# A change to a kernel

A Trainium2 kernel in raw Bass. Each change is traced through the code before it is run; then its result is given, and at the end why.

## The inputs

From the reference program:

~~~python
kernel_name = 'mk_recurrent_d1_jaxref_r8_78c6a6'
~~~

The reference program's inputs, by name, type and shape:

~~~text
L0_attn_h: float32 [4, 512, 128]
L0_attn_Wq: float32 [128, 1024]
L0_attn_Wk: float32 [128, 1024]
L0_attn_Wv: float32 [128, 1024]
L0_attn_Wo: float32 [1024, 128]
L0_attn_gamma: float32 [128]
L0_attn_beta: float32 [128]
L0_ffn_router_w: float32 [8, 128]
L0_ffn_gate_w: float32 [8, 352, 128]
L0_ffn_up_w: float32 [8, 352, 128]
L0_ffn_down_w: float32 [8, 128, 352]
~~~

## The kernel

This version passes the check below. Parts that the changes do not touch are left out, as marked.

~~~python
from contextlib import ExitStack
import concourse.bass as bass
from concourse import mybir
F32 = mybir.dt.float32
F32R = mybir.dt.float32r
I32, U32 = mybir.dt.int32, mybir.dt.uint32
ALU = mybir.AluOpType
ACT = mybir.ActivationFunctionType
AX_X = mybir.AxisListType.X
P = 128
D = 128
BATCH, SEQ = 4, 512
TOKENS = BATCH * SEQ
TILES = TOKENS // P
BT = SEQ // P
GROUPS = TILES // BT
HEADS, DH = 16, 64
PAIRS = HEADS // 2
UNITS = BATCH * PAIRS
SCALE = 1.0 / DH ** 0.5
LN_EPS = 1e-5
EXPERTS, INTER = 8, 352
STEPS = 4
CHOICES = 2
PICKS = CHOICES * TOKENS
SLOTS = (PICKS + (P - 1) * EXPERTS) // P + 1
ROW = D + 2
CHUNKS = [128, 128, 96]
NC = len(CHUNKS)
A, B = 0, 1
def program(nc, x_in, wqkv_in, wo_in, gamma_in, beta_in, router_in, gate_up_in, down_in, out):
    ctx = ExitStack()
    with ctx:
        def sb(name, shape, dt=F32):
            return ctx.enter_context(nc.sbuf_tensor(name, shape, dt))
        def sem(name):
            return ctx.enter_context(nc.semaphore(name))
# ... lines 38 to 43 left out
        xnT = tokens_t[:, 0:TOKENS]
        x_unit = tokens_t[:, TOKENS:].rearrange("p (s t) -> p s t", s=2)
        ident = sb("ident", [P, P])
        gamma = sb("gamma", [P, D])
        beta = sb("beta", [P, D])
# ... lines 49 to 55 left out
        router = sb("router", [D, EXPERTS])
# ... lines 57 to 62 left out
        before = sb("before", [P, P])
# ... lines 64 to 79 left out
        down = sb("down", [P, EXPERTS, NC, D])
        down_flat = down[:].rearrange("p e c d -> p (e c d)")
        rows = sb("rows", [P, 4, D])
        rows_meta = sb("rows_meta", [P, SLOTS, 2])
# ... lines 84 to 87 left out
        wqkv = sb("wqkv", [D, PAIRS, 3, P])
        wqk_split = sb("wqk_split", [D, PAIRS, 2, 2, P], F32R)
        wo = sb("wo", [P, PAIRS, D])
        wo_flat = wo[:].rearrange("p a d -> p (a d)")
        w_unit = sb("w_unit", [D, 2, 2, 2, P], F32R)
        q_hi = sb("q_hi", [P, SEQ], F32R)
        q_lo = sb("q_lo", [P, SEQ], F32R)
        k_hi = sb("k_hi", [P, SEQ], F32R)
        k_lo = sb("k_lo", [P, SEQ], F32R)
        q_stack = sb("q_stack", [P, 2, 2, SEQ], F32R)
        k_hi_stack = sb("k_hi_stack", [P, 2, 2, SEQ], F32R)
        k_lo_stack = sb("k_lo_stack", [P, 2, 2, SEQ], F32R)
# ... lines 100 to 109 left out
        up_w = tokens_t[:, 0:EXPERTS * INTER]
        late = sb("late", [P, 2 * 2 * BT * SEQ])
        probsT = late[:].rearrange("p (s h j i) -> p s h j i", s=2, h=2, j=BT)
        blank = late[:, 0:SLOTS * ROW].rearrange("p (i c) -> p i c", c=ROW)
        picked = late[:, 0:TILES * CHOICES * D].rearrange("p (t k d) -> p t k d", k=CHOICES, d=D)
        attnT = sb("attnT", [P, SEQ])
        bank = [ctx.enter_context(nc.psum_tensor(f"bank{i}", [P, SEQ], F32)) for i in range(3)]
        score = ctx.enter_context(nc.psum_tensor("score", [P, BT, SEQ], F32))
        extra = ctx.enter_context(nc.psum_tensor("extra", [P, SEQ], F32))
        misc = [bank[0], bank[1]]
        tr_bank = [bank[2], extra]
        logits_bank, order_bank = bank[2], extra
# ... lines 122 to 125 left out
        sorted_rows = nc.dram_tensor("sorted_rows", [SLOTS * P, ROW], F32).ap()
        results = nc.dram_tensor("results", [PICKS + SLOTS * P, D], F32).ap()
        x_loaded = [sem(f"x_loaded{g}") for g in range(GROUPS)]
        router_loaded, const_loaded, wqkv_loaded, wo_loaded = sem("router_loaded"), sem("const_loaded"), sem("wqkv_loaded"), sem("wo_loaded")
        gate_up_loaded, down_loaded, meta_loaded = sem("gate_up_loaded"), sem("down_loaded"), sem("meta_loaded")
        rows_loaded = [sem(f"rows_loaded{s}") for s in range(4)]
        returned = [sem(f"returned{s}") for s in range(4)]
# ... lines 133 to 135 left out
        xnT_ready, xnT_hi_ready, xnT_f32_ready, xnT_lo_ready = sem("xnT_ready"), sem("xnT_hi_ready"), sem("xnT_f32_ready"), sem("xnT_lo_ready")
        logits_ready, shifted_ready, router_exp_ready, route_step = sem("logits_ready"), sem("shifted_ready"), sem("router_exp_ready"), sem("route_step")
        wqk_hi_ready, wqk_lo_ready = sem("wqk_hi_ready"), sem("wqk_lo_ready")
# ... lines 139 to 141 left out
        blank_step, blank_ready, blank_moved, scattered, staged_ready = sem("blank_step"), sem("blank_ready"), sem("blank_moved"), sem("scattered"), sem("staged_ready")
# ... lines 143 to 145 left out
        product_ready, result_ready, index_ready = sem("product_ready"), sem("result_ready"), sem("index_ready")
        z_copied, summed_ready, gate_silu_ready = sem("z_copied"), sem("summed_ready"), sem("gate_silu_ready")
        unit_loaded = [sem("unit_loaded0"), sem("unit_loaded1")]
        stack_loaded = [sem("stack_loaded0"), sem("stack_loaded1")]
        q_ready, k_ready, v_ready = sem("q_ready"), sem("k_ready"), sem("v_ready")
        q_hi_ready, q_lo_ready, k_hi_ready, k_lo_ready, v_copied = (
            sem("q_hi_ready"), sem("q_lo_ready"), sem("k_hi_ready"), sem("k_lo_ready"), sem("v_copied"))
# ... lines 153 to 160 left out
        def group(t, g):
            return t[:, bass.ds(g * BT, BT), :] if not isinstance(g, int) else t[:, g * BT:(g + 1) * BT, :]
        def cols(t, g, n):
            return t[:, bass.ds(g * n, n)] if not isinstance(g, int) else t[:, g * n:(g + 1) * n]
        def columns(t, at, n):
            return t[:, bass.ds(at, n)] if not isinstance(at, int) else t[:, at:at + n]
        def spread(t, n):
            return t.unsqueeze(2).to_broadcast([t.shape[0], t.shape[1], n])
# ... lines 169 to 177 left out
        def over_tiles(eng, body):
            for s in range(4):
                body(s, s, 0)
            with eng.Fori(1, SLOTS // 4 - 1) as j:
                for s in range(4):
                    body(4 * j + s, s, j)
            for s in range(4):
                body(SLOTS - 4 + s, s, SLOTS // 4 - 1)
        def is_first(u):
            return isinstance(u, int) and u == 0
        def from_unit(u, n):
            return not isinstance(u, int) or u >= n
        def is_last(u, n):
            return isinstance(u, int) and u == n - 1
        @block.sync
        def _(sp):
            for g in range(GROUPS):
                sp.dma_start(group(x, g), group(x_in, g)).then_inc(x_loaded[g], 16)
            sp.dma_start(router[:], router_in).then_inc(router_loaded, 16)
            sp.dma_start(wqkv[:], wqkv_in).then_inc(wqkv_loaded, 16)
            sp.wait_ge(blank_ready, 1)
            sp.dma_start(sorted_rows.rearrange("(i p) c -> p i c", p=P), blank).then_inc(blank_moved, 16)
            sp.dma_start(wo[:], wo_in).then_inc(wo_loaded, 16)
            for c in range(NC):
                sp.dma_start(down[0:CHUNKS[c], :, c, :], down_in.rearrange("(e i) d -> i e d", e=EXPERTS)
                             [c * P:c * P + CHUNKS[c], :, :]).then_inc(down_loaded, 16)
            sp.dma_start(gamma[:], gamma_in.partition_broadcast(P)).then_inc(const_loaded, 16)
            sp.dma_start(beta[:], beta_in.partition_broadcast(P)).then_inc(const_loaded, 16)
            def load_unit(u, slot):
                b, pair = u // PAIRS, u % PAIRS
                if isinstance(u, int):
                    w_src, x_src = wqk_split[:, pair], xnT[:, b * SEQ:(b + 1) * SEQ]
                else:
                    w_src = wqk_split[:, bass.ds(pair, 1)].rearrange("p o a s c -> p (o a) s c")
                    x_src = xnT[:, bass.ds(b * SEQ, SEQ)]
                if not isinstance(u, int) or u >= 2:
                    sp.wait_ge(v_ready, u - 1)
                sp.dma_start(w_unit[:, slot].bitcast(F32), w_src.bitcast(F32)).then_inc(unit_loaded[slot], 16)
                sp.dma_start(x_unit[:, slot, :], x_src).then_inc(unit_loaded[slot], 16)
            def stack_unit(u, slot):
                for ready, src, stacks in ((q_hi_ready, q_hi, [q_stack[0:DH, slot]]),
                                           (q_lo_ready, q_lo, [q_stack[DH:P, slot]]),
                                           (k_hi_ready, k_hi, [k_hi_stack[0:DH, slot], k_hi_stack[DH:P, slot]]),
                                           (k_lo_ready, k_lo, [k_lo_stack[0:DH, slot], k_lo_stack[DH:P, slot]])):
                    sp.wait_ge(ready, u + 1)
                    for dst in stacks:
                        for h in (A, B):
                            sp.dma_start(dst[:, h, :].bitcast(F32), src[h * DH:(h + 1) * DH, :].bitcast(F32)).then_inc(stack_loaded[slot], 16)
            sp.wait_ge(wqk_lo_ready, 1)
            sp.wait_ge(xnT_f32_ready, GROUPS)
            load_unit(0, 0)
            load_unit(1, 1)
            stack_unit(0, 0)
            stack_unit(1, 1)
            with sp.Fori(0, UNITS // 2 - 1) as i:
                load_unit(2 * i + 2, 0)
                stack_unit(2 * i + 2, 0)
                load_unit(2 * i + 3, 1)
                stack_unit(2 * i + 3, 1)
            sp.wait_ge(v_ready, UNITS)
            for part, w in ((0, gate_w), (1, up_w)):
                sp.dma_start(w.rearrange("p (e n) -> p e n", e=EXPERTS), gate_up_in.rearrange("e p n -> p e n")[:, :, part * INTER:(part + 1) * INTER])\
                    .then_inc(gate_up_loaded, 16)
            sp.wait_ge(scattered, 16 * (PICKS // P))
            def load_rows(i, s, j):
                if from_unit(i, 4):
                    sp.wait_ge(rows_t_ready, i - 3)
                src = sorted_rows[i * P:(i + 1) * P, 0:D] if isinstance(i, int) else sorted_rows[bass.ds(i * P, P), 0:D]
                sp.dma_start(rows[:, s, :], src).then_inc(rows_loaded[s], 16)
                if is_last(i, 4):
                    sp.dma_start(rows_meta[:], sorted_rows.rearrange("(i p) c -> p i c", p=P)[:, :, D:ROW])\
                        .then_inc(meta_loaded, 16)
            over_tiles(sp, load_rows)
            for s in range(4):
                sp.wait_ge(returned[s], 16 * (SLOTS // 4))
            by_token = results[0:PICKS, :].rearrange("(t p k) d -> p t k d", p=P, k=CHOICES)
            for g in range(GROUPS):
                sp.dma_start(picked[:, g * BT:(g + 1) * BT], by_token[:, g * BT:(g + 1) * BT]).then_inc(picked_loaded[g], 16)
            for g in range(GROUPS):
                sp.wait_ge(fin_ready, g + 1)
                sp.dma_start(group(out, g), group(z, g)).then_inc(stored, 16)
            sp.wait_ge(stored, 16 * GROUPS)
        @block.gpsimd
        def _(pool):
# ... lines 262 to 271 left out
            for e in range(EXPERTS):
                nc.gpsimd.memset(rank[:, :, e], float(EXPERTS - e)).then_inc(consts_ready, 1)
            nc.gpsimd.memset(ones[:], 1.0).then_inc(order_consts, 1)
            pool.wait_ge(order_consts, 1)
            nc.gpsimd.affine_select(out=before[:], in_=ones[:], compare_op=ALU.is_gt, fill=0.0,
                                    base=0, pattern=[[1, P]], channel_multiplier=-1).then_inc(order_consts, 1)
            nc.gpsimd.iota(order_int[:, 0:TILES], pattern=[[P, TILES]], base=0, channel_multiplier=0).then_inc(order_consts, 1)
            nc.gpsimd.iota(order_int[:, TILES:], pattern=[[1, SLOTS]], base=0, channel_multiplier=0).then_inc(order_consts, 1)
            nc.gpsimd.iota(meta[:, :, :, 0].bitcast(U32), pattern=[[CHOICES * P, TILES], [1, CHOICES]], base=0,
                           channel_multiplier=CHOICES).then_inc(order_consts, 1)
            pool.wait_ge(order_consts, 4)
            nc.gpsimd.tensor_copy(order[:], order_int[:]).then_inc(order_float, 1)
            nc.gpsimd.memset(blank, 0.0).then_inc(blank_step, 1)
            pool.wait_ge(blank_step, 1)
            nc.gpsimd.iota(blank[:, :, D].bitcast(U32), pattern=[[P, SLOTS]], base=PICKS, channel_multiplier=1)\
                .then_inc(blank_ready, 1)
            def normalise(n, kind, half):
                pool.wait_ge(inv_ready, n + 1)
                pool.sem_inc(pool_turn, 1)
                for it in (2 * half, 2 * half + 1):
                    nc.gpsimd.tensor_scalar(probs[:, kind, it, :], probs[:, kind, it, :],
                                            inv_sum[:, kind, it:it + 1], 1.0, ALU.mult, ALU.mult)\
                        .then_inc(probs_ready, 1)
            def scatter_tokens(t, k):
                u = CHOICES * t + k
                nc.gpsimd.tensor_copy(staged[:, 0:D], xn[:, bass.ds(t, 1), :].rearrange("p o d -> p (o d)"))\
                    .then_inc(staged_ready, 1)
                nc.gpsimd.tensor_copy(staged[:, D:ROW], meta[:, bass.ds(t, 1), k, :].rearrange("p o c -> p (o c)"))\
                    .then_inc(staged_ready, 1)
                nc.gpsimd.tensor_copy(staged_position[:], position_int[:, bass.ds(u, 1)]).then_inc(staged_ready, 1)
                pool.wait_ge(staged_ready, 3 * (u + 1))
                pool.sem_inc(pool_turn, 1)
                nc.gpsimd.indirect_dma_start(out=sorted_rows, out_offset=bass.IndirectOffsetOnAxis(ap=staged_position[:], axis=0),
                                             in_=staged[:], in_offset=None, bounds_check=SLOTS * P - 1)\
                    .then_inc(scattered, 16)
            with pool.Fori(0, TILES) as t:
                for k in range(CHOICES):
                    n = STEPS * (CHOICES * t + k)
                    normalise(n, A, 0)
                    normalise(n + 1, A, 1)
                    pool.wait_ge(positions_ready, 1)
                    pool.wait_ge(blank_moved, 16)
                    scatter_tokens(t, k)
                    normalise(n + 2, B, 0)
                    normalise(n + 3, B, 1)
                    pool.wait_ge(scattered, 16 * (CHOICES * t + k + 1))
                    pool.sem_inc(pool_turn, 1)
            def return_rows(i, s, j):
                if s == 0 and not isinstance(i, int):
                    pool.wait_ge(fin_var_ready, j)
                    pool.sem_inc(pool_turn, 1)
                    nc.gpsimd.tensor_tensor(rstd[:, 0:2], var_eps[:, 0:2], minus_half[:, 0:2], ALU.pow)\
# ... lines 324 to 329 left out
                if is_first(i):
                    pool.wait_ge(meta_loaded, 16)
                nc.gpsimd.tensor_copy(rows_index[:, s:s + 1], index.bitcast(U32)).then_inc(index_ready, 1)
                pool.wait_ge(index_ready, i + 1)
                pool.wait_ge(result_ready, i + 1)
                pool.sem_inc(pool_turn, 1)
                nc.gpsimd.indirect_dma_start(out=results, out_offset=bass.IndirectOffsetOnAxis(ap=rows_index[:, s:s + 1], axis=0),
                                             in_=result[:, s, :], in_offset=None, bounds_check=PICKS + SLOTS * P - 1)\
                    .then_inc(returned[s], 16)
            over_tiles(pool, return_rows)
        @block.scalar
        def _(act):
            for g in range(GROUPS):
                act.wait_ge(xnT_ready, g + 1)
                nc.scalar.activation(cols(xnT_hi, g, SEQ), score[:, g, :], ACT.Copy).then_inc(xnT_hi_ready, 1)
                nc.scalar.activation(cols(xnT, g, SEQ), score[:, g, :], ACT.Copy).then_inc(xnT_f32_ready, 1)
            act.wait_ge(wqkv_loaded, 16)
            nc.scalar.activation(wqk_split[:, :, :, 0, :], wqkv[:, :, 0:2, :], ACT.Copy).then_inc(wqk_hi_ready, 1)
            def copy_hi(u, ready, b, hi, hi_ready):
                act.wait_ge(ready, u + 1)
                nc.scalar.activation(hi[:], misc[b][:], ACT.Copy).then_inc(hi_ready, 1)
            def exps(n, kind, half):
                act.wait_ge(bias_ready, n + 1)
                if from_unit(n, STEPS):
                    act.wait_ge(probsT_ready, 2 * (n - STEPS + 1))
                for it in (2 * half, 2 * half + 1):
                    nc.scalar.activation(probs[:, kind, it, :], score[:, it, :], ACT.Exp,
                                         bias=exp_bias[:, kind, it:it + 1], scale=SCALE,
                                         accum_out=exp_sum[:, kind, it:it + 1]).then_inc(exp_ready, 1)
            def copy_probsT(n, u, slot, kind, half):
                if kind == A and half == 0 and from_unit(u, 2):
                    act.wait_ge(attn_ready, u - 1)
                it = 2 * half
                act.wait_ge(probsT_ready, 2 * n + 1)
                nc.scalar.activation(probsT[:, slot, kind, :, it * P:(it + 1) * P],
                                     tr_bank[0][:].rearrange("p (j i) -> p j i", i=P), ACT.Copy)\
                    .then_inc(copied_by_act, 1)
            def copy_attn(u, slot):
                act.wait_ge(attn_ready, u + 1)
                nc.scalar.activation(attnT[:], misc[PV_BANK[slot]][:], ACT.Copy).then_inc(attn_copied, 1)
            copy_hi(0, q_ready, Q_BANK[0], q_hi, q_hi_ready)
            copy_hi(0, k_ready, K_BANK[0], k_hi, k_hi_ready)
            act.wait_ge(shifted_ready, 1)
            nc.scalar.activation(prob[:], left[:], ACT.Exp).then_inc(router_exp_ready, 1)
            def unit(u, slot, turn):
                nxt, n = 1 - slot, STEPS * u
                if from_unit(u, 2):
                    copy_attn(u - 2, slot)
                if not is_last(u, UNITS):
                    act.wait_ge(stack_loaded[slot], 16 * STACK_DMAS * (turn + 1))
                    copy_hi(u + 1, q_ready, Q_BANK[nxt], q_hi, q_hi_ready)
                exps(n, A, 0)
                if from_unit(u, 1):
                    copy_probsT(n - 2, u - 1, nxt, B, 0)
                if not is_last(u, UNITS):
                    copy_hi(u + 1, k_ready, K_BANK[nxt], k_hi, k_hi_ready)
                if from_unit(u, 1):
                    copy_probsT(n - 1, u - 1, nxt, B, 1)
                exps(n + 1, A, 1)
                if is_first(u):
                    act.wait_ge(blank_moved, 16)
                    nc.scalar.activation(z[:], xn[:], ACT.Copy).then_inc(z_copied, 1)
                copy_probsT(n, u, slot, A, 0)
                exps(n + 2, B, 0)
                copy_probsT(n + 1, u, slot, A, 1)
                exps(n + 3, B, 1)
# ... lines 396 to 419 left out
        def _(dve):
            def scale_group(g):
                dve.wait_ge(rstd_ready, g + 1)
                for t in range(BT):
                    tile = g * BT + t
                    last = nc.vector.tensor_scalar(xn[:, tile, :], x[:, tile, :], first_mean_var[:, g, t, 0:1],
                                                   first_rstd[:, tile:tile + 1], ALU.subtract, ALU.mult)
                last.then_inc(xn_ready, 1)
            for g in range(GROUPS):
                dve.wait_ge(x_loaded[g], 16)
                for t in range(BT):
                    last = nc.vector.bn_stats(stats[:, t, :], x[:, g * BT + t, :])
                last.then_inc(stat_step, 1)
                dve.wait_ge(stat_step, 2 * g + 1)
                for t in range(BT):
                    last = nc.vector.bn_aggr(first_mean_var[:, g, t, :], stats[:, t, :])
                last.then_inc(stat_step, 1)
                dve.wait_ge(stat_step, 2 * g + 2)
                if g >= 1:
                    dve.wait_ge(rstd_ready, g)
                nc.vector.tensor_scalar(var_eps[:], first_mean_var[:, g, :, 1], 1.0, LN_EPS, ALU.mult, ALU.add)\
                    .then_inc(var_ready, 1)
                if g >= 1:
                    scale_group(g - 1)
            scale_group(GROUPS - 1)
            for g in range(GROUPS):
                dve.wait_ge(xnT_f32_ready, g + 1)
                nc.vector.tensor_tensor(cols(xnT_lo, g, SEQ), score[:, g, :], cols(xnT_hi, g, SEQ).bitcast(F32),
                                        ALU.subtract).then_inc(xnT_lo_ready, 1)
            dve.wait_ge(wqk_hi_ready, 1)
            nc.vector.tensor_tensor(wqk_split[:, :, :, 1, :], wqkv[:, :, 0:2, :],
                                    wqk_split[:, :, :, 0, :].bitcast(F32), ALU.subtract).then_inc(wqk_lo_ready, 1)
            step = [0]
            def link(instruction):
                step[0] += 1
                instruction.then_inc(route_step, 1)
                dve.wait_ge(route_step, step[0])
            lg = logits_bank[:, 0:TILES * EXPERTS].rearrange("p (t e) -> p t e", e=EXPERTS)
            dve.wait_ge(logits_ready, 1)
            link(nc.vector.reduce_max(best[:], lg, AX_X))
            nc.vector.tensor_tensor(left[:], lg, spread(best[:], EXPERTS), ALU.subtract).then_inc(shifted_ready, 1)
            def pick(values, out):
                link(nc.vector.reduce_max(best[:], values, AX_X))
                link(nc.vector.tensor_tensor(eq[:], values, spread(best[:], EXPERTS), ALU.is_equal))
                link(nc.vector.tensor_tensor(eq[:], eq[:], rank[:], ALU.mult))
                link(nc.vector.reduce_max(best[:], eq[:], AX_X))
                link(nc.vector.tensor_tensor(out, eq[:], spread(best[:], EXPERTS), ALU.is_equal))
# ... lines 467 to 512 left out
                link(nc.vector.reduce_sum(expert_of[:], above[:], AX_X))
                nc.vector.tensor_scalar(expert_int[:], expert_of[:], float(EXPERTS - 1), None, ALU.min)\
                    .then_inc(experts_ready, 1)
            def copy_lo(u, ready_hi, hi, lo, lo_ready, b):
                dve.wait_ge(ready_hi, u + 1)
                nc.vector.tensor_tensor(lo[:], misc[b][:], hi[:].bitcast(F32), ALU.subtract).then_inc(lo_ready, 1)
            def maxima(n, kind, half):
                its = slice(2 * half, 2 * half + 2)
                dve.wait_ge(scores_ready, 2 * (n + 1))
                nc.vector.reduce_max(row_max[:, kind, its], score[:, its, :], AX_X).then_inc(max_ready, 1)
                dve.wait_ge(max_ready, n + 1)
                nc.vector.tensor_scalar(exp_bias[:, kind, its], row_max[:, kind, its], -SCALE, None, ALU.mult)\
                    .then_inc(bias_ready, 1)
            def inverse(n, kind, half):
                its = slice(2 * half, 2 * half + 2)
                dve.wait_ge(exp_ready, 2 * (n + 1))
                nc.vector.reciprocal(inv_sum[:, kind, its], exp_sum[:, kind, its]).then_inc(inv_ready, 1)
            def copy_v(u, slot):
                dve.wait_ge(v_ready, u + 1)
                nc.vector.tensor_copy(v_unit[:, slot].rearrange("p t c -> p (t c)"), misc[V_BANK[slot]][:])\
                    .then_inc(v_copied, 1)
            def copy_probsT(n, u, slot, kind, half):
                if kind == A and half == 0 and from_unit(u, 2):
                    dve.wait_ge(attn_ready, u - 1)
                it = 2 * half + 1
                dve.wait_ge(probsT_ready, 2 * n + 2)
                nc.vector.tensor_copy(probsT[:, slot, kind, :, it * P:(it + 1) * P],
                                      tr_bank[1][:].rearrange("p (j i) -> p j i", i=P)).then_inc(copied_by_dve, 1)
            def add_proj(u, slot):
                dve.wait_ge(proj_ready, u + 1)
                to = group(z, u // PAIRS)
                nc.vector.tensor_tensor(to, misc[PROJ_BANK[slot]][:].rearrange("p (t d) -> p t d", d=D), to, ALU.add)\
                    .then_inc(proj_added, 1)
            copy_lo(0, q_hi_ready, q_hi, q_lo, q_lo_ready, Q_BANK[0])
            copy_lo(0, k_hi_ready, k_hi, k_lo, k_lo_ready, K_BANK[0])
            route()
            def unit(u, slot, turn):
                nxt, n = 1 - slot, STEPS * u
                if from_unit(u, 1):
                    inverse(n - 1, B, 1)
                maxima(n, A, 0)
                if not is_last(u, UNITS):
                    copy_lo(u + 1, q_hi_ready, q_hi, q_lo, q_lo_ready, Q_BANK[nxt])
                if from_unit(u, 1):
                    copy_probsT(n - 2, u - 1, nxt, B, 0)
                inverse(n, A, 0)
                maxima(n + 1, A, 1)
                if not is_last(u, UNITS):
                    copy_lo(u + 1, k_hi_ready, k_hi, k_lo, k_lo_ready, K_BANK[nxt])
                if is_first(u):
                    sort()
                copy_v(u, slot)
                if from_unit(u, 1):
                    copy_probsT(n - 1, u - 1, nxt, B, 1)
                inverse(n + 1, A, 1)
                maxima(n + 2, B, 0)
                if from_unit(u, 2):
                    add_proj(u - 2, slot)
                if is_first(u):
                    dve.wait_ge(z_copied, 1)
                copy_probsT(n, u, slot, A, 0)
                inverse(n + 2, B, 0)
                maxima(n + 3, B, 1)
                copy_probsT(n + 1, u, slot, A, 1)
# ... lines 577 to 663 left out
        def _(pe):
            def split_matmul(dst, w_hi, w_lo, m_hi, m_lo):
                nc.tensor.matmul(dst, w_hi, m_hi, start=True, stop=False)
                nc.tensor.matmul(dst, w_hi, m_lo, start=False, stop=False)
                return nc.tensor.matmul(dst, w_lo, m_hi, start=False, stop=True)
            pe.wait_ge(ident_ready, 1)
            for g in range(GROUPS):
                pe.wait_ge(xn_ready, g + 1)
                for t in range(BT):
                    last = nc.tensor.transpose(score[:, g, t * P:(t + 1) * P], xn[:, g * BT + t, :], ident[:])
                last.then_inc(xnT_ready, 1)
            pe.wait_ge(router_loaded, 16)
            pe.wait_ge(xnT_f32_ready, GROUPS)
            for t in range(TILES):
                last = nc.tensor.matmul(logits_bank[:, t * EXPERTS:(t + 1) * EXPERTS], xnT[:, t * P:(t + 1) * P],
                                        router[:], start=True, stop=True)
            last.then_inc(logits_ready, 1)
            def early(value):
                if not isinstance(value, int):
                    pe.compute_val(value)
                return value
            def project(u, slot, turn, part, b, ready, at):
                if part == 0:
                    pe.wait_ge(unit_loaded[slot], 32 * (turn + 1))
                w = w_unit[:, slot, part]
                split_matmul(misc[b][:], w[:, 0, :], w[:, 1, :], columns(xnT_hi, at, SEQ), columns(xnT_lo, at, SEQ))\
                    .then_inc(ready, 1)
            def project_v(u, slot, b, at):
                w = columns(wqkv_flat, at, P)
                for jt in range(BT):
                    last = nc.tensor.matmul(misc[b][:, jt * P:(jt + 1) * P], x_unit[:, slot, jt * P:(jt + 1) * P], w,
                                            start=True, stop=True)
                last.then_inc(v_ready, 1)
            def scores(n, kind, half, slot, turn):
                if kind == A and half == 0:
                    pe.wait_ge(stack_loaded[slot], 16 * STACK_DMAS * (turn + 1))
                if from_unit(n, 2):
                    pe.wait_ge(exp_ready, 2 * (n - 1))
                for it in (2 * half, 2 * half + 1):
                    q = q_stack[:, slot, kind, it * P:(it + 1) * P]
                    nc.tensor.matmul(score[:, it, :], q, k_hi_stack[:, slot, kind, :], start=True, stop=False)
                    nc.tensor.matmul(score[:, it, :], q, k_lo_stack[:, slot, kind, :], start=False, stop=True)\
                        .then_inc(scores_ready, 1)
            def transposes(n, kind, half):
                if is_first(n):
                    pe.wait_ge(order_read, 1)
                for j, copied in ((0, copied_by_act), (1, copied_by_dve)):
                    it = 2 * half + j
                    pe.wait_ge(probs_ready, 2 * n + j + 1)
                    if from_unit(n, 1):
                        pe.wait_ge(copied, n)
                    for jt in range(BT):
                        last = nc.tensor.transpose(tr_bank[j][:, jt * P:(jt + 1) * P],
                                                   probs[:, kind, it, jt * P:(jt + 1) * P], ident[:])
                    last.then_inc(probsT_ready, 1)
            def attend(u, slot, key_tiles):
# ... lines 720 to 728 left out
                if key_tiles[-1] == BT - 1:
                    last.then_inc(attn_ready, 1)
            def out_project(u, b, at):
                pe.wait_ge(attn_copied, u + 1)
                w = columns(wo_flat, at, D)
                for it in range(BT):
                    last = nc.tensor.matmul(misc[b][:, it * D:(it + 1) * D], attnT[:, it * P:(it + 1) * P], w,
                                            start=True, stop=True)
                last.then_inc(proj_ready, 1)
            pe.wait_ge(wo_loaded, 16)
            pe.wait_ge(xnT_lo_ready, GROUPS)
            project(0, 0, 0, 0, Q_BANK[0], q_ready, 0)
            project(0, 0, 0, 1, K_BANK[0], k_ready, 0)
            def count():
                pe.wait_ge(order_consts, 2)
                pe.wait_ge(running_ready, 1)
                ranks, counts = order_bank[:, 0:TILES * EXPERTS], order_bank[:, TILES * EXPERTS:(TILES + 1) * EXPERTS]
                nc.tensor.matmul(ranks, before[:], both[:].rearrange("p t e -> p (t e)"), start=True, stop=False)
                nc.tensor.matmul(ranks, ones[:], left[:].rearrange("p t e -> p (t e)"), start=False, stop=True)
                nc.tensor.matmul(counts, ones[:], running[:, 1, TILES - 1, :], start=True, stop=True)\
                    .then_inc(order_counted, 1)
            def unit(u, slot, turn):
                more = not is_last(u, UNITS)
                nxt, n = 1 - slot, STEPS * u
                next_tokens = early((u + 1) // PAIRS * SEQ)
                v_weights = early(u % PAIRS * (3 * P) + 2 * P)
                out_weights = early((u - 2) % PAIRS * D) if from_unit(u, 2) else None
                scores(n, A, 0, slot, turn)
                if more:
                    if is_first(u):
                        pe.wait_ge(k_lo_ready, 1)
                    project(u + 1, nxt, turn + slot, 0, Q_BANK[nxt], q_ready, next_tokens)
                    if from_unit(u, 2):
                        pe.wait_ge(attn_copied, u - 1)
                    else:
                        pe.wait_ge(*((v_copied, 1) if u else (q_lo_ready, 1)))
                    project(u + 1, nxt, turn + slot, 1, K_BANK[nxt], k_ready, next_tokens)
                if is_first(u):
                    count()
                if from_unit(u, 1):
                    transposes(n - 2, B, 0)
                scores(n + 1, A, 1, slot, turn)
                if more:
                    pe.wait_ge(q_lo_ready, u + 2)
                else:
                    pe.wait_ge(proj_added, u - 2)
                project_v(u, slot, V_BANK[slot], v_weights)
                if from_unit(u, 1):
                    transposes(n - 1, B, 1)
                scores(n + 2, B, 0, slot, turn)
                if from_unit(u, 2):
                    if more:
                        pe.wait_ge(k_lo_ready, u + 2)
                    out_project(u - 2, PROJ_BANK[slot], out_weights)
                transposes(n, A, 0)
                if from_unit(u, 1):
                    pe.wait_ge(v_copied, u + 1)
                    attend(u - 1, nxt, (0, 1))
                scores(n + 3, B, 1, slot, turn)
                transposes(n + 1, A, 1)
                if from_unit(u, 1):
                    attend(u - 1, nxt, (2, 3))
            over_units(pe, unit)
            transposes(STEPS * UNITS - 2, B, 0)
            transposes(STEPS * UNITS - 1, B, 1)
            out_project(UNITS - 2, PROJ_BANK[0], (UNITS - 2) % PAIRS * D)
# ... lines 795 to 846 left out
            pe.wait_ge(gate_up_loaded, 32)
            pe.wait_ge(down_loaded, 16 * NC)
            over_tiles(pe, tile)
            down_product(SLOTS - 2, 0, early(expert(SLOTS - 2) * (NC * D)))
            transpose_hidden(SLOTS - 1, 1)
            down_product(SLOTS - 1, 1, early(expert(SLOTS - 1) * (NC * D)))
Q_BANK = [1, 0]
K_BANK = [0, 1]
V_BANK = [0, 1]
PROJ_BANK = [1, 0]
PV_BANK = [1, 0]
STACK_DMAS = 12
LN_STEPS = 4
def kernel(L0_attn_h, L0_attn_Wq, L0_attn_Wk, L0_attn_Wv, L0_attn_Wo, L0_attn_gamma, L0_attn_beta,
           L0_ffn_router_w, L0_ffn_gate_w, L0_ffn_up_w, L0_ffn_down_w):
# ... lines 862 to 864 left out
    def tiles(a):
        return np.asarray(a).reshape(TILES, P, D).transpose(1, 0, 2)
    def pairs(w):
        return np.asarray(w).reshape(D, PAIRS, P)
    arrays = {
# ... lines 870 to 880 left out
    args = [nc.dram_tensor(name, a.shape, mybir.dt.from_np(a.dtype), kind="ExternalInput").ap()
            for name, a in arrays.items()]
    out = nc.dram_tensor("out", (P, TILES, D), F32, kind="ExternalOutput").ap()
# ... lines 884 to 888 left out
~~~

## The check

Each version is built for the chip and then run in the instruction-level simulator with its race detector on. The run must end, and the outputs must be finite and agree with the reference within bounds. A version can fail by a data race, a semaphore race, a deadlock, NaN or inf, wrong values, a read of memory that it has not written, or a refusal by the build. The simulator fills memory that was never written with NaN and refuses most reads of bytes that still belong to an earlier tile.

## Change 1, to the kernel above

~~~diff
--- before.py
+++ after.py
@@ -20,6 +20,7 @@
 SCALE = 1.0 / DH ** 0.5
 LN_EPS = 1e-5
 EXPERTS, INTER = 8, 352
+SPLITS = [slice(0, 2), slice(2, PAIRS)]
 STEPS = 4
 CHOICES = 2
 PICKS = CHOICES * TOKENS
@@ -110,7 +111,6 @@
         up_w = tokens_t[:, 0:EXPERTS * INTER]
         late = sb("late", [P, 2 * 2 * BT * SEQ])
         probsT = late[:].rearrange("p (s h j i) -> p s h j i", s=2, h=2, j=BT)
-        blank = late[:, 0:SLOTS * ROW].rearrange("p (i c) -> p i c", c=ROW)
         picked = late[:, 0:TILES * CHOICES * D].rearrange("p (t k d) -> p t k d", k=CHOICES, d=D)
         attnT = sb("attnT", [P, SEQ])
         bank = [ctx.enter_context(nc.psum_tensor(f"bank{i}", [P, SEQ], F32)) for i in range(3)]
@@ -126,7 +126,8 @@
         sorted_rows = nc.dram_tensor("sorted_rows", [SLOTS * P, ROW], F32).ap()
         results = nc.dram_tensor("results", [PICKS + SLOTS * P, D], F32).ap()
         x_loaded = [sem(f"x_loaded{g}") for g in range(GROUPS)]
-        router_loaded, const_loaded, wqkv_loaded, wo_loaded = sem("router_loaded"), sem("const_loaded"), sem("wqkv_loaded"), sem("wo_loaded")
+        router_loaded, const_loaded, wo_loaded = sem("router_loaded"), sem("const_loaded"), sem("wo_loaded")
+        wqkv_loaded = [sem("wqkv_loaded0"), sem("wqkv_loaded1")]
         gate_up_loaded, down_loaded, meta_loaded = sem("gate_up_loaded"), sem("down_loaded"), sem("meta_loaded")
         rows_loaded = [sem(f"rows_loaded{s}") for s in range(4)]
         returned = [sem(f"returned{s}") for s in range(4)]
@@ -146,7 +147,7 @@
         product_ready, result_ready, index_ready = sem("product_ready"), sem("result_ready"), sem("index_ready")
         z_copied, summed_ready, gate_silu_ready = sem("z_copied"), sem("summed_ready"), sem("gate_silu_ready")
         unit_loaded = [sem("unit_loaded0"), sem("unit_loaded1")]
-        stack_loaded = [sem("stack_loaded0"), sem("stack_loaded1")]
+        stack_loaded = [[sem(f"stack_loaded{slot}{kind}") for kind in "AB"] for slot in range(2)]
         q_ready, k_ready, v_ready = sem("q_ready"), sem("k_ready"), sem("v_ready")
         q_hi_ready, q_lo_ready, k_hi_ready, k_lo_ready, v_copied = (
             sem("q_hi_ready"), sem("q_lo_ready"), sem("k_hi_ready"), sem("k_lo_ready"), sem("v_copied"))
@@ -193,16 +194,10 @@
         def _(sp):
             for g in range(GROUPS):
                 sp.dma_start(group(x, g), group(x_in, g)).then_inc(x_loaded[g], 16)
-            sp.dma_start(router[:], router_in).then_inc(router_loaded, 16)
-            sp.dma_start(wqkv[:], wqkv_in).then_inc(wqkv_loaded, 16)
-            sp.wait_ge(blank_ready, 1)
-            sp.dma_start(sorted_rows.rearrange("(i p) c -> p i c", p=P), blank).then_inc(blank_moved, 16)
-            sp.dma_start(wo[:], wo_in).then_inc(wo_loaded, 16)
-            for c in range(NC):
-                sp.dma_start(down[0:CHUNKS[c], :, c, :], down_in.rearrange("(e i) d -> i e d", e=EXPERTS)
-                             [c * P:c * P + CHUNKS[c], :, :]).then_inc(down_loaded, 16)
-            sp.dma_start(gamma[:], gamma_in.partition_broadcast(P)).then_inc(const_loaded, 16)
-            sp.dma_start(beta[:], beta_in.partition_broadcast(P)).then_inc(const_loaded, 16)
+            for part, pairs in enumerate(SPLITS):
+                sp.dma_start(wqkv[:, pairs], wqkv_in[:, pairs]).then_inc(wqkv_loaded[part], 16)
+                if part == 0:
+                    sp.dma_start(router[:], router_in).then_inc(router_loaded, 16)
             def load_unit(u, slot):
                 b, pair = u // PAIRS, u % PAIRS
                 if isinstance(u, int):
@@ -215,20 +210,41 @@
                 sp.dma_start(w_unit[:, slot].bitcast(F32), w_src.bitcast(F32)).then_inc(unit_loaded[slot], 16)
                 sp.dma_start(x_unit[:, slot, :], x_src).then_inc(unit_loaded[slot], 16)
             def stack_unit(u, slot):
-                for ready, src, stacks in ((q_hi_ready, q_hi, [q_stack[0:DH, slot]]),
-                                           (q_lo_ready, q_lo, [q_stack[DH:P, slot]]),
-                                           (k_hi_ready, k_hi, [k_hi_stack[0:DH, slot], k_hi_stack[DH:P, slot]]),
-                                           (k_lo_ready, k_lo, [k_lo_stack[0:DH, slot], k_lo_stack[DH:P, slot]])):
-                    sp.wait_ge(ready, u + 1)
-                    for dst in stacks:
-                        for h in (A, B):
-                            sp.dma_start(dst[:, h, :].bitcast(F32), src[h * DH:(h + 1) * DH, :].bitcast(F32)).then_inc(stack_loaded[slot], 16)
+                sp.wait_ge(q_hi_ready, u + 1)
+                for h in (A, B):
+                    def move(dst, src):
+                        sp.dma_start(dst[:, h, :].bitcast(F32), src[h * DH:(h + 1) * DH, :].bitcast(F32))\
+                            .then_inc(stack_loaded[slot][h], 16)
+                    move(q_stack[0:DH, slot], q_hi)
+                    if h == A:
+                        sp.wait_ge(q_lo_ready, u + 1)
+                    move(q_stack[DH:P, slot], q_lo)
+                    if h == A:
+                        sp.wait_ge(k_hi_ready, u + 1)
+                    move(k_hi_stack[0:DH, slot], k_hi)
+                    move(k_hi_stack[DH:P, slot], k_hi)
+                    if h == A:
+                        sp.wait_ge(k_lo_ready, u + 1)
+                    move(k_lo_stack[0:DH, slot], k_lo)
+                    move(k_lo_stack[DH:P, slot], k_lo)
             sp.wait_ge(wqk_lo_ready, 1)
-            sp.wait_ge(xnT_f32_ready, GROUPS)
+            sp.wait_ge(xnT_f32_ready, 1)
             load_unit(0, 0)
             load_unit(1, 1)
             stack_unit(0, 0)
+            sp.wait_ge(blank_ready, 1)
+            by_place = sorted_rows.rearrange("(i p) c -> p i c", p=P)
+            sp.dma_start(by_place[:, :, 0:D], rows[:, 0:1, :].to_broadcast([P, SLOTS, D])).then_inc(blank_moved, 16)
+            sp.dma_start(by_place[:, :, D:ROW], rows_meta[:]).then_inc(blank_moved, 16)
             stack_unit(1, 1)
+            sp.dma_start(wo[:], wo_in).then_inc(wo_loaded, 16)
+            for c in range(NC):
+                sp.dma_start(down[0:CHUNKS[c], :, c, :], down_in.rearrange("(e i) d -> i e d", e=EXPERTS)
+                             [c * P:c * P + CHUNKS[c], :, :]).then_inc(down_loaded, 16)
+            sp.dma_start(gamma[:], gamma_in.partition_broadcast(P)).then_inc(const_loaded, 16)
+            sp.dma_start(beta[:], beta_in.partition_broadcast(P)).then_inc(const_loaded, 16)
+            sp.wait_ge(wqk_lo_ready, len(SPLITS))
+            sp.wait_ge(xnT_f32_ready, GROUPS)
             with sp.Fori(0, UNITS // 2 - 1) as i:
                 load_unit(2 * i + 2, 0)
                 stack_unit(2 * i + 2, 0)
@@ -245,7 +261,7 @@
                 src = sorted_rows[i * P:(i + 1) * P, 0:D] if isinstance(i, int) else sorted_rows[bass.ds(i * P, P), 0:D]
                 sp.dma_start(rows[:, s, :], src).then_inc(rows_loaded[s], 16)
                 if is_last(i, 4):
-                    sp.dma_start(rows_meta[:], sorted_rows.rearrange("(i p) c -> p i c", p=P)[:, :, D:ROW])\
+                    sp.dma_start(rows_meta[:], by_place[:, :, D:ROW])\
                         .then_inc(meta_loaded, 16)
             over_tiles(sp, load_rows)
             for s in range(4):
@@ -281,9 +297,10 @@
                            channel_multiplier=CHOICES).then_inc(order_consts, 1)
             pool.wait_ge(order_consts, 4)
             nc.gpsimd.tensor_copy(order[:], order_int[:]).then_inc(order_float, 1)
-            nc.gpsimd.memset(blank, 0.0).then_inc(blank_step, 1)
+            nc.gpsimd.memset(rows[:, 0, :], 0.0)
+            nc.gpsimd.memset(rows_meta[:], 0.0).then_inc(blank_step, 1)
             pool.wait_ge(blank_step, 1)
-            nc.gpsimd.iota(blank[:, :, D].bitcast(U32), pattern=[[P, SLOTS]], base=PICKS, channel_multiplier=1)\
+            nc.gpsimd.iota(rows_meta[:, :, 0].bitcast(U32), pattern=[[P, SLOTS]], base=PICKS, channel_multiplier=1)\
                 .then_inc(blank_ready, 1)
             def normalise(n, kind, half):
                 pool.wait_ge(inv_ready, n + 1)
@@ -310,7 +327,7 @@
                     normalise(n, A, 0)
                     normalise(n + 1, A, 1)
                     pool.wait_ge(positions_ready, 1)
-                    pool.wait_ge(blank_moved, 16)
+                    pool.wait_ge(blank_moved, 32)
                     scatter_tokens(t, k)
                     normalise(n + 2, B, 0)
                     normalise(n + 3, B, 1)
@@ -339,12 +356,16 @@
             over_tiles(pool, return_rows)
         @block.scalar
         def _(act):
+            def split_hi(part):
+                act.wait_ge(wqkv_loaded[part], 16)
+                pairs = SPLITS[part]
+                nc.scalar.activation(wqk_split[:, pairs, :, 0, :], wqkv[:, pairs, 0:2, :], ACT.Copy)\
+                    .then_inc(wqk_hi_ready, 1)
+            split_hi(0)
             for g in range(GROUPS):
                 act.wait_ge(xnT_ready, g + 1)
                 nc.scalar.activation(cols(xnT_hi, g, SEQ), score[:, g, :], ACT.Copy).then_inc(xnT_hi_ready, 1)
                 nc.scalar.activation(cols(xnT, g, SEQ), score[:, g, :], ACT.Copy).then_inc(xnT_f32_ready, 1)
-            act.wait_ge(wqkv_loaded, 16)
-            nc.scalar.activation(wqk_split[:, :, :, 0, :], wqkv[:, :, 0:2, :], ACT.Copy).then_inc(wqk_hi_ready, 1)
             def copy_hi(u, ready, b, hi, hi_ready):
                 act.wait_ge(ready, u + 1)
                 nc.scalar.activation(hi[:], misc[b][:], ACT.Copy).then_inc(hi_ready, 1)
@@ -369,6 +390,7 @@
                 nc.scalar.activation(attnT[:], misc[PV_BANK[slot]][:], ACT.Copy).then_inc(attn_copied, 1)
             copy_hi(0, q_ready, Q_BANK[0], q_hi, q_hi_ready)
             copy_hi(0, k_ready, K_BANK[0], k_hi, k_hi_ready)
+            split_hi(1)
             act.wait_ge(shifted_ready, 1)
             nc.scalar.activation(prob[:], left[:], ACT.Exp).then_inc(router_exp_ready, 1)
             def unit(u, slot, turn):
@@ -376,9 +398,13 @@
                 if from_unit(u, 2):
                     copy_attn(u - 2, slot)
                 if not is_last(u, UNITS):
-                    act.wait_ge(stack_loaded[slot], 16 * STACK_DMAS * (turn + 1))
+                    if is_first(u):
+                        exps(n, A, 0)
+                    for kind in (A, B):
+                        act.wait_ge(stack_loaded[slot][kind], 16 * STACK_DMAS * (turn + 1))
                     copy_hi(u + 1, q_ready, Q_BANK[nxt], q_hi, q_hi_ready)
-                exps(n, A, 0)
+                if not is_first(u):
+                    exps(n, A, 0)
                 if from_unit(u, 1):
                     copy_probsT(n - 2, u - 1, nxt, B, 0)
                 if not is_last(u, UNITS):
@@ -387,7 +413,6 @@
                     copy_probsT(n - 1, u - 1, nxt, B, 1)
                 exps(n + 1, A, 1)
                 if is_first(u):
-                    act.wait_ge(blank_moved, 16)
                     nc.scalar.activation(z[:], xn[:], ACT.Copy).then_inc(z_copied, 1)
                 copy_probsT(n, u, slot, A, 0)
                 exps(n + 2, B, 0)
@@ -425,7 +450,7 @@
                     last = nc.vector.tensor_scalar(xn[:, tile, :], x[:, tile, :], first_mean_var[:, g, t, 0:1],
                                                    first_rstd[:, tile:tile + 1], ALU.subtract, ALU.mult)
                 last.then_inc(xn_ready, 1)
-            for g in range(GROUPS):
+            def statistics(g):
                 dve.wait_ge(x_loaded[g], 16)
                 for t in range(BT):
                     last = nc.vector.bn_stats(stats[:, t, :], x[:, g * BT + t, :])
@@ -439,23 +464,39 @@
                     dve.wait_ge(rstd_ready, g)
                 nc.vector.tensor_scalar(var_eps[:], first_mean_var[:, g, :, 1], 1.0, LN_EPS, ALU.mult, ALU.add)\
                     .then_inc(var_ready, 1)
-                if g >= 1:
-                    scale_group(g - 1)
-            scale_group(GROUPS - 1)
-            for g in range(GROUPS):
+            def tokens_lo(g):
                 dve.wait_ge(xnT_f32_ready, g + 1)
                 nc.vector.tensor_tensor(cols(xnT_lo, g, SEQ), score[:, g, :], cols(xnT_hi, g, SEQ).bitcast(F32),
                                         ALU.subtract).then_inc(xnT_lo_ready, 1)
-            dve.wait_ge(wqk_hi_ready, 1)
-            nc.vector.tensor_tensor(wqk_split[:, :, :, 1, :], wqkv[:, :, 0:2, :],
-                                    wqk_split[:, :, :, 0, :].bitcast(F32), ALU.subtract).then_inc(wqk_lo_ready, 1)
+            def split_lo(part):
+                dve.wait_ge(wqk_hi_ready, part + 1)
+                pairs = SPLITS[part]
+                nc.vector.tensor_tensor(wqk_split[:, pairs, :, 1, :], wqkv[:, pairs, 0:2, :],
+                                        wqk_split[:, pairs, :, 0, :].bitcast(F32), ALU.subtract).then_inc(wqk_lo_ready, 1)
+            statistics(0)
+            statistics(1)
+            scale_group(0)
+            statistics(2)
+            scale_group(1)
+            split_lo(0)
+            tokens_lo(0)
+            statistics(3)
+            scale_group(2)
+            scale_group(3)
+            for g in range(1, GROUPS):
+                tokens_lo(g)
             step = [0]
             def link(instruction):
                 step[0] += 1
                 instruction.then_inc(route_step, 1)
                 dve.wait_ge(route_step, step[0])
+            def copy_lo(u, ready_hi, hi, lo, lo_ready, b):
+                dve.wait_ge(ready_hi, u + 1)
+                nc.vector.tensor_tensor(lo[:], misc[b][:], hi[:].bitcast(F32), ALU.subtract).then_inc(lo_ready, 1)
+            copy_lo(0, q_hi_ready, q_hi, q_lo, q_lo_ready, Q_BANK[0])
+            copy_lo(0, k_hi_ready, k_hi, k_lo, k_lo_ready, K_BANK[0])
             lg = logits_bank[:, 0:TILES * EXPERTS].rearrange("p (t e) -> p t e", e=EXPERTS)
-            dve.wait_ge(logits_ready, 1)
+            dve.wait_ge(logits_ready, GROUPS)
             link(nc.vector.reduce_max(best[:], lg, AX_X))
             nc.vector.tensor_tensor(left[:], lg, spread(best[:], EXPERTS), ALU.subtract).then_inc(shifted_ready, 1)
             def pick(values, out):
@@ -513,9 +554,6 @@
                 link(nc.vector.reduce_sum(expert_of[:], above[:], AX_X))
                 nc.vector.tensor_scalar(expert_int[:], expert_of[:], float(EXPERTS - 1), None, ALU.min)\
                     .then_inc(experts_ready, 1)
-            def copy_lo(u, ready_hi, hi, lo, lo_ready, b):
-                dve.wait_ge(ready_hi, u + 1)
-                nc.vector.tensor_tensor(lo[:], misc[b][:], hi[:].bitcast(F32), ALU.subtract).then_inc(lo_ready, 1)
             def maxima(n, kind, half):
                 its = slice(2 * half, 2 * half + 2)
                 dve.wait_ge(scores_ready, 2 * (n + 1))
@@ -539,12 +577,13 @@
                 nc.vector.tensor_copy(probsT[:, slot, kind, :, it * P:(it + 1) * P],
                                       tr_bank[1][:].rearrange("p (j i) -> p j i", i=P)).then_inc(copied_by_dve, 1)
             def add_proj(u, slot):
+                if is_first(u):
+                    dve.wait_ge(z_copied, 1)
                 dve.wait_ge(proj_ready, u + 1)
                 to = group(z, u // PAIRS)
                 nc.vector.tensor_tensor(to, misc[PROJ_BANK[slot]][:].rearrange("p (t d) -> p t d", d=D), to, ALU.add)\
                     .then_inc(proj_added, 1)
-            copy_lo(0, q_hi_ready, q_hi, q_lo, q_lo_ready, Q_BANK[0])
-            copy_lo(0, k_hi_ready, k_hi, k_lo, k_lo_ready, K_BANK[0])
+            split_lo(1)
             route()
             def unit(u, slot, turn):
                 nxt, n = 1 - slot, STEPS * u
@@ -568,8 +607,6 @@
                 maxima(n + 2, B, 0)
                 if from_unit(u, 2):
                     add_proj(u - 2, slot)
-                if is_first(u):
-                    dve.wait_ge(z_copied, 1)
                 copy_probsT(n, u, slot, A, 0)
                 inverse(n + 2, B, 0)
                 maxima(n + 3, B, 1)
@@ -666,18 +703,22 @@
                 nc.tensor.matmul(dst, w_hi, m_hi, start=True, stop=False)
                 nc.tensor.matmul(dst, w_hi, m_lo, start=False, stop=False)
                 return nc.tensor.matmul(dst, w_lo, m_hi, start=False, stop=True)
+            def logits(g):
+                pe.wait_ge(xnT_f32_ready, g + 1)
+                for t in range(g * BT, (g + 1) * BT):
+                    last = nc.tensor.matmul(logits_bank[:, t * EXPERTS:(t + 1) * EXPERTS], xnT[:, t * P:(t + 1) * P],
+                                            router[:], start=True, stop=True)
+                last.then_inc(logits_ready, 1)
             pe.wait_ge(ident_ready, 1)
             for g in range(GROUPS):
                 pe.wait_ge(xn_ready, g + 1)
                 for t in range(BT):
                     last = nc.tensor.transpose(score[:, g, t * P:(t + 1) * P], xn[:, g * BT + t, :], ident[:])
                 last.then_inc(xnT_ready, 1)
-            pe.wait_ge(router_loaded, 16)
-            pe.wait_ge(xnT_f32_ready, GROUPS)
-            for t in range(TILES):
-                last = nc.tensor.matmul(logits_bank[:, t * EXPERTS:(t + 1) * EXPERTS], xnT[:, t * P:(t + 1) * P],
-                                        router[:], start=True, stop=True)
-            last.then_inc(logits_ready, 1)
+                if g == 0:
+                    pe.wait_ge(router_loaded, 16)
+                else:
+                    logits(g - 1)
             def early(value):
                 if not isinstance(value, int):
                     pe.compute_val(value)
@@ -695,8 +736,8 @@
                                             start=True, stop=True)
                 last.then_inc(v_ready, 1)
             def scores(n, kind, half, slot, turn):
-                if kind == A and half == 0:
-                    pe.wait_ge(stack_loaded[slot], 16 * STACK_DMAS * (turn + 1))
+                if half == 0:
+                    pe.wait_ge(stack_loaded[slot][kind], 16 * STACK_DMAS * (turn + 1))
                 if from_unit(n, 2):
                     pe.wait_ge(exp_ready, 2 * (n - 1))
                 for it in (2 * half, 2 * half + 1):
@@ -735,10 +776,10 @@
                     last = nc.tensor.matmul(misc[b][:, it * D:(it + 1) * D], attnT[:, it * P:(it + 1) * P], w,
                                             start=True, stop=True)
                 last.then_inc(proj_ready, 1)
-            pe.wait_ge(wo_loaded, 16)
-            pe.wait_ge(xnT_lo_ready, GROUPS)
+            pe.wait_ge(xnT_lo_ready, 1)
             project(0, 0, 0, 0, Q_BANK[0], q_ready, 0)
             project(0, 0, 0, 1, K_BANK[0], k_ready, 0)
+            logits(GROUPS - 1)
             def count():
                 pe.wait_ge(order_consts, 2)
                 pe.wait_ge(running_ready, 1)
@@ -757,6 +798,8 @@
                 if more:
                     if is_first(u):
                         pe.wait_ge(k_lo_ready, 1)
+                        pe.wait_ge(xnT_lo_ready, GROUPS)
+                        pe.wait_ge(wo_loaded, 16)
                     project(u + 1, nxt, turn + slot, 0, Q_BANK[nxt], q_ready, next_tokens)
                     if from_unit(u, 2):
                         pe.wait_ge(attn_copied, u - 1)
@@ -855,7 +898,7 @@
 V_BANK = [0, 1]
 PROJ_BANK = [1, 0]
 PV_BANK = [1, 0]
-STACK_DMAS = 12
+STACK_DMAS = 6
 LN_STEPS = 4
 def kernel(L0_attn_h, L0_attn_Wq, L0_attn_Wk, L0_attn_Wv, L0_attn_Wo, L0_attn_gamma, L0_attn_beta,
            L0_ffn_router_w, L0_ffn_gate_w, L0_ffn_up_w, L0_ffn_down_w):
~~~

### Trace

1. The hunks in diff order.
 - Constants: `SPLITS` cuts the 8 pairs into 0:2 and 2:8.
 - The `blank` view of `late` is dropped. `wqkv_loaded` becomes two semaphores, and `stack_loaded` becomes a semaphore per slot and kind.
 - SP: wqkv is loaded in two parts with the router between them. `stack_unit` goes kind by kind. The `xnT_f32_ready` wait drops to 1. The blank fill moves after `stack_unit(0, 0)` and is sourced from `rows` and `rows_meta`. The wo, down, gamma and beta loads move after `stack_unit(1, 1)`.
 - Pool: memsets and iota now target `rows` and `rows_meta`; `blank_moved` goes to 32.
 - ScalarE: `split_hi(0)` comes early and `split_hi(1)` late. `exps(0, A, 0)` precedes the stack waits in unit 0. The `blank_moved` wait is removed.
 - VectorE: statistics, `tokens_lo` and `split_lo` are interleaved; `copy_lo(0)` moves ahead of the logits reads; the `z_copied` wait moves into `add_proj`.
 - PE: `logits(g)` is per group. The `wo_loaded` and full `xnT_lo_ready` waits move into unit 0. `STACK_DMAS` becomes 6.

2. Split weights. `load_unit(0, 0)` and `load_unit(1, 1)` read pairs 0 and 1 and token columns 0:512 of `xnT`. Part 0 of `SPLITS` covers pairs 0 and 1. SP waits `wqk_lo_ready` 1, which follows `split_lo(0)`, which waits `wqk_hi_ready` 1 from `split_hi(0)`, which waits `wqkv_loaded[0]` 16. Columns 0:512 need `xnT_f32_ready` 1. From unit 2 on, SP waits `wqk_lo_ready` 2 and `xnT_f32_ready` 4 first. Both reads are covered.

3. VectorE startup. Can `tokens_lo(0)` before `statistics(3)` stall? It needs `xnT_f32_ready` 1, hence `xnT_ready` 1 and `xn_ready` 1, which `scale_group(0)` gives earlier on the same queue. PE after group 0 waits only `router_loaded` 16, whose DMA has no gate. `stat_step` still counts 1 to 8 in group order. No stall arises here.

4. Score banks. Does `scores(0, A, 0)` overwrite `score[:, 0:2]` while `tokens_lo(1)` reads bank 1, now that PE waited only `xnT_lo_ready` 1? That call waits `stack_loaded[0][A]` 96, which contains the `q_lo` move, issued after `q_lo_ready` 1. `copy_lo(0, q_hi_ready, ...)` stands after all four `tokens_lo` on VectorE, whose queue is strict FIFO by the Trainium skill's PSUM page. The chain of waits puts the reads first.

5. Stack counts. Each kind has six moves: two into `q_stack`, two into `k_hi_stack`, two into `k_lo_stack`. 6 × 16 = 96 per turn, matching `16 * STACK_DMAS * (turn + 1)` with `STACK_DMAS = 6`. ScalarE waits both kinds before `copy_hi(u + 1, ...)`, so `q_hi` and `k_hi` are not overwritten under the moves; `q_lo` and `k_lo` follow `q_hi_ready` and `k_hi_ready`. The counts agree.

6. Logits. `logits(0)` to `logits(2)` run in the transpose loop and `logits(3)` after the two projections, giving `logits_ready` 4. VectorE waits `GROUPS` = 4. The projections need `unit_loaded[0]` 32, which does not depend on logits. `split_lo(1)` waits `split_hi(1)`, which precedes ScalarE's `shifted_ready` wait. That ordering is acyclic.

7. The moved wo load. SP in order: `load_unit(0, 0)`, `load_unit(1, 1)`, `stack_unit(0, 0)`, the wait `blank_ready` 1, two blank DMAs, `stack_unit(1, 1)`, and only then `sp.dma_start(wo[:], wo_in).then_inc(wo_loaded, 16)`. What must hold before `stack_unit(1, 1)` gets through? It opens with `sp.wait_ge(q_hi_ready, u + 1)`, that is 2.

8. Who supplies `q_hi_ready` 2? The first increment is `copy_hi(0, ...)`. The second is `copy_hi(u + 1, q_ready, ...)` in ScalarE's unit 0, which waits `q_ready` 2. `q_ready` 1 comes from `project(0, 0, 0, 0, ...)`; `q_ready` 2 comes from `project(u + 1, nxt, turn + slot, 0, Q_BANK[nxt], q_ready, next_tokens)` in PE's unit 0. No other printed line increments either one.

9. What stands before that projection on PE? After `scores(0, A, 0)`, under `if is_first(u)`: `pe.wait_ge(k_lo_ready, 1)`, `pe.wait_ge(xnT_lo_ready, GROUPS)`, `pe.wait_ge(wo_loaded, 16)`. The first two are met, by steps 3 and 4. The third needs the wo DMA, which SP has not issued: SP sits at `q_hi_ready` 2, which needs this very projection. The cycle is PE on `wo_loaded`, SP on `q_hi_ready`, ScalarE on `q_ready`, back to PE.

10. Could something break the cycle? The SP block is printed whole, and it holds the only `wo_loaded` increment. `over_units` is left out, but unit 0 must be traced with `u` the integer 0 for `is_first` to fire, and `sort()` and `count()` depend on that. In the old order wo was issued before any `stack_unit`, behind only `blank_ready`. Nothing printed releases the wait.

11. Remaining places. The blank fill reads `rows[:, 0:1, :]`, a zero-step source, and a DMA source may repeat. The two Pool memsets precede the `blank_step` increment on one queue, and each core serves its own partitions of both. `rows` is next written by `load_rows` after `scattered`, and scattering waits `blank_moved` 32. The `late` alias with `probsT` is gone, so the removed ScalarE `blank_moved` wait has nothing left to protect. In the code's text the `z_copied` wait moves into `add_proj`, under `is_first(u)`, ahead of its write of `z`. Nothing fails earlier here.

12. Weighing. The startup reordering, the halved stack counts and the blank sources close. The `wo_loaded` wait in PE's unit 0 is circular with SP's position before the wo DMA on every schedule, since the sequencers run their waits in order. The forecast is that the run stops with PE, SP, ScalarE and then the others waiting for ever, before any output is stored.

Verdict before the run: it deadlocks (chance of passing: 3 in 100).

### Result

The version deadlocked.

~~~text
DeadlockException: Deadlock detected!
simulate(): machine quiescent with 22 timeline(s) still parked — deadlock:
  core 0 I-1133: parked on SemWait { wait: SyncWait { sync_type: semaphore, id: 176, ant_name: Some("q_hi_ready"), wait_mode: sem_ge_imm, wait_value: Some(2), wait_reg: None }, receive_overhead_ns: 7 }
  core 0 I-1820: parked on SemWait { wait: SyncWait { sync_type: semaphore, id: 106, ant_name: Some("wo_loaded"), wait_mode: sem_ge_imm, wait_value: Some(16), wait_reg: None }, receive_overhead_ns: 12 }
  core 0 I-331: parked on SemWait { wait: SyncWait { sync_type: semaphore, id: 185, ant_name: Some("inv_ready"), wait_mode: sem_ge_reg, wait_value: None, wait_reg: Some("Pool_tmp_328") }, receive_overhead_ns: 8 }
  core 0 I-615: parked on SemWait { wait: SyncWait { sync_type: semaphore, id: 173, ant_name: Some("q_ready"), wait_mode: sem_ge_imm, wait_value: Some(2), wait_reg: None }, receive_overhead_ns: 8 }
[cut]
~~~

## Trying a fix

Step 9 found it: the message parks `q_hi_ready` at 2 (SP, `stack_unit(1, 1)`), `wo_loaded` at 16 (PE, unit 0) and `q_ready` at 2 (ScalarE). `inv_ready` follows; the rest is cut. The ungated wo load must be issued before SP's wait, leaving PE's guard whole.

~~~diff
--- before.py
+++ after.py
@@ -237,6 +237,6 @@
             sp.dma_start(by_place[:, :, 0:D], rows[:, 0:1, :].to_broadcast([P, SLOTS, D])).then_inc(blank_moved, 16)
             sp.dma_start(by_place[:, :, D:ROW], rows_meta[:]).then_inc(blank_moved, 16)
+            sp.dma_start(wo[:], wo_in).then_inc(wo_loaded, 16)
             stack_unit(1, 1)
-            sp.dma_start(wo[:], wo_in).then_inc(wo_loaded, 16)
             for c in range(NC):
                 sp.dma_start(down[0:CHUNKS[c], :, c, :], down_in.rearrange("(e i) d -> i e d", e=EXPERTS)
~~~

SP now reaches the wo load after `stack_unit(0, 0)` and `blank_ready`, which need only the projections before PE's unit 0 and Pool's startup. PE then gets 16 and can supply `q_ready` 2. No count or allocation changes. The `down`, `gamma` and `beta` loads stay late. The remaining risk is a hidden race: `add_proj` may miss its `z_copied` wait inside a loop, yet `proj_ready` already follows ScalarE's copy through `attn_copied`. Chance of passing: 90 in 100.

The patched version passed the check.

The pass confirms that issuing the wo load before `stack_unit(1, 1)` frees the run; the patched version was not run on a chip. It cures the fault and gives up only the wo load's place behind that call. PE's wait could instead stand before the first `out_project`. "(SP, `stack_unit(1, 1)`)" is not in the message: it names no engine, and `I-1133` lies between ScalarE's `I-615` and PE's `I-1820`, so likely VectorE's `copy_lo`. The `add_proj` worry guesses at the left-out `over_units`.

## Why change 1 failed

The rule is in the code: each engine runs its own waits in order, so a ring of waits, each ahead of the increment that the next one needs, never opens. Before change 1 the wo load preceded every `stack_unit`, behind only the wait for `blank_ready`. The Trainium skill's hang page lists unsatisfiable semaphore waits as a cause of hangs, so a chip would hang too (not run).

The trace in hindsight. The forecast of a deadlock was right, and steps 7 to 9, which decided it, hold. Recounted: 6 × 16 = 96 for each kind and turn, `logits_ready` reaches 4, and `wo_loaded` has one increment.

Two places lean on the left-out `over_units`. Step 10 takes unit 0 as the integer 0, which the parked `wo_loaded` wait confirms. Step 11 relies on the `z_copied` wait in `add_proj`, whose `is_first(u)` asks for the integer 0; should it be missing, `proj_ready` still follows ScalarE's copy of `z`, through `attn_copied` and ScalarE's own order.

The deadlock tested nothing later. The patched version keeps the split loads, the new stack counts and the blank sources, and it passed, so the simulator accepts them and no second fault showed.

To carry over. When a load is moved later on an issuing queue, list the waits now ahead of it and trace each back to its increment; if the chain needs an increment that stands behind an engine's wait for that load, the waits form a ring. An increment that the same engine makes before that wait, such as PE's first `q_ready` here, does no harm.
